# A change to a kernel

A Trainium2 kernel in raw Bass. Each change is traced through the code before it is run; then its result is given, and at the end why.

## The inputs

The reference program's inputs, by name, type and shape:

~~~text
x: float32 [1250, 768]
src: int32 [41250]
dst: int32 [41250]
L0_gnn_Wsrc: float32 [2, 768, 768]
L0_gnn_bsrc: float32 [2, 768]
L0_gnn_Wdst: float32 [2, 768, 768]
L0_gnn_bdst: float32 [2, 768]
L0_gnn_attn: float32 [2, 8, 96]
L0_gnn_ln_w: float32 [2, 768]
L0_gnn_ln_b: float32 [2, 768]
L0_gnn_on_w: float32 [768]
L0_gnn_on_b: float32 [768]
L0_mix_W_qkv: float32 [768, 2304]
L0_mix_b_qkv: float32 [2304]
L0_mix_W_out: float32 [768, 768]
L0_mix_b_out: float32 [768]
L0_ffn_in_weight: float32 [384, 768]
L0_ffn_in_bias: float32 [384]
L0_ffn_out_weight: float32 [384, 768]
~~~

## The kernel

This version passes the check below. Parts that the changes do not touch are left out, as marked.

~~~python
from contextlib import ExitStack, contextmanager
import concourse.bass as bass
from concourse import mybir
F32, BF16, I32 = mybir.dt.float32, mybir.dt.bfloat16, mybir.dt.int32
ALU, ACT, AX = mybir.AluOpType, mybir.ActivationFunctionType, mybir.AxisListType
P = 128
N, D, E = 1250, 768, 41250
LAYERS, H = 2, 8
HD = D // H
NT = -(-N // P)
FULL = N // P
LAST = N - FULL * P
KC = D // P
HALF = D // 2
# ... lines 15 to 25 left out
S = 32
# ... lines 27 to 37 left out
BANK = 512
# ... lines 39 to 57 left out
def allocator(nc, ctx):
    def sb(name, shape, dtype=F32):
        return ctx.enter_context(nc.sbuf_tensor(name, shape, dtype))
# ... lines 61 to 80 left out
class Norm:
# ... lines 82 to 94 left out
    def vector(self, dve, data, gain=None, offset=None):
        with dve.Fori(0, NT) as t:
            for half in range(2):
                dve.bn_stats(rows_of(self.stats, t * 2 + half),
                             rows_of(data[:, :, half * HALF:(half + 1) * HALF], t)).then_inc(self.stats_done, 1)
# ... lines 100 to 246 left out
def persistent(nc, sb):
    def dram(name, shape, dtype=F32):
        return nc.dram_tensor(name, shape, dtype).ap()
    return dict(
        nc=nc,
        ident=sb("ident", [P, P]),
# ... lines 253 to 281 left out
BANKS = 4
# ... lines 283 to 311 left out
def attend(layer, ahead, sums, table, local_rows, run_flags, src_index, dst_local, first_dst, still_first, block_of, sum_of,
           iota_row, split_of, ident, head_rows, quarter_mask, dst_rows, sems, nc, **_):
    with ExitStack() as ctx:
        def sb(name, shape, dtype=F32):
            return ctx.enter_context(nc.sbuf_tensor(f"{name}_{layer}", shape, dtype))
        def psum(name):
            return ctx.enter_context(nc.psum_tensor(f"{name}_{layer}", [P, BANK], F32))
# ... lines 319 to 335 left out
        turned = [psum(f"at_turned{c}") for c in range(BANKS)]
# ... lines 337 to 349 left out
        with nc.Block() as block:
# ... lines 351 to 393 left out
            def _(act):
                def bend(m, b, c, first=False):
# ... lines 396 to 398 left out
                    act.activation(relu[c][:], turned[chunk(b, c)][:], ACT.Relu, scale=attn_size[:, c:c + 1]).then_inc(bent, 1)
# ... lines 400 to 441 left out
            def _(pe):
                def turn_chunk(m, b, round, at, c):
# ... lines 444 to 447 left out
                    for j in range(G):
                        into = turned[chunk(b, c)][:, j * P:(j + 1) * P]
                        pe.matmul(into, dst_rows[:, bass.ds(at[j], 1), c * P:(c + 1) * P].rearrange("p o d -> p (o d)"),
                                  place[b][:, j * P:(j + 1) * P], start=True, stop=False)
                        last = pe.matmul(into, rows[b][:, j, c * P:(c + 1) * P], ident[:],
                                         is_transpose=True, start=False, stop=True)
                    last.then_inc(turned_done, 1)
                def turn_linear(m):
                    pe.wait_ge(linear_ready, m + 1)
                    pe.wait_ge(scanned, m * SCANS + (SCANS - 1))
                    pe.matmul(heads[:, 0:P], linear[:].rearrange("p j r -> p (j r)"), ident[:], is_transpose=True, start=True, stop=False)
# ... lines 459 to 468 left out
                def turn_back(m):
                    pe.wait_ge(weights_ready, m * EXPS + EXPS)
                    pe.wait_ge(scanned, m * SCANS + (SCANS + 3))
                    pe.transpose(back[:, 0:P], shifted[:], ident[:]).then_inc(turned_back, 1)
# ... lines 473 to 641 left out
assert CUT <= BANK
def load_and_mix(keep, x, src, dst, W_qkv, b_qkv, nodes_t, kv, wq, q_bias, wq_loaded, q_bias_loaded, nc, nodes, ident, iota_p, node_of, iota_row,
                 row_valid, head_mask, head_rows, quarter_mask, src_pad, dst_pad, unsorted, **_):
    with ExitStack() as ctx:
# ... lines 646 to 653 left out
        here, after, falls = sb("mx_here", [EP, ER]), sb("mx_after", [EP, ER]), sb("mx_falls", [EP, ER])
        count, ones = sb("mx_count", [EP, 1]), sb("mx_ones", [EP, P])
        shift = sb("mx_shift", [P, NT])
        turned = ctx.enter_context(nc.psum_tensor("mx_turned", [P, 2 * BANK], F32))
        key_ps = ctx.enter_context(nc.psum_tensor("mx_key_ps", [P, 2, BANK], F32))
        value_ps = ctx.enter_context(nc.psum_tensor("mx_value_ps", [P, 2, BANK], F32))
        kv_ps = ctx.enter_context(nc.psum_tensor("mx_kv_ps", [P, 2, BANK], F32))
        falls_ps = kv_ps[:, 0, BANK - 1:BANK]
# ... lines 662 to 670 left out
        with nc.Block() as block:
            @block.sync
            def _(sp):
# ... lines 674 to 676 left out
                def load_w(s):
                    for half in range(2):
                        at = (s + 1) * D + half * HALF
                        sp.dma_start(w[s][:, :, half * HALF:(half + 1) * HALF],
                                     W_qkv[:, at:at + HALF].rearrange("(c p) n -> p c n", p=P)).then_inc(w_loaded[s][half], 16)
# ... lines 682 to 694 left out
            def _(pool):
                pool.memset(ident[:], 0.0).then_inc(made, 1)
                pool.memset(row_valid[:], 1.0).then_inc(made, 1)
                pool.wait_ge(made, 2)
                pool.affine_select(out=ident[:], in_=ident[:], compare_op=ALU.not_equal, fill=1.0, base=0,
# ... lines 700 to 712 left out
            def _(act):
# ... lines 714 to 719 left out
                def copy_turned(t):
                    act.wait_ge(turned_done, t + 1)
                    act.activation(nodes_t[:, :, t * P:(t + 1) * P], turned[:, 0:D].rearrange("p (c n) -> p c n", c=KC), ACT.Copy).then_inc(turned_copied, 1)
# ... lines 723 to 745 left out
            def _(pe):
                def turn(t):
# ... lines 748 to 750 left out
                    for c in range(KC):
                        last = pe.transpose(turned[:, c * P:(c + 1) * P], nodes[:, t, c * P:(c + 1) * P], ident[:])
                    last.then_inc(turned_done, 1)
                def product(t, s, ps, taken, done):
                    if t:
                        pe.wait_ge(taken, t)
                    for half in range(2):
                        if t == 0:
                            pe.wait_ge(w_loaded[s][half], 16)
                        for c in range(KC):
                            last = pe.matmul(ps[:, half, 0:HALF], nodes_t[:, c, t * P:(t + 1) * P], w[s][:, c, half * HALF:(half + 1) * HALF],
# ... lines 762 to 789 left out
            def _(dve):
# ... lines 791 to 798 left out
                def measure(g):
                    first, n = PARTS[g]
                    dve.wait_ge(x_loaded[g], 16 if first + n <= FULL else 32)
                    for t in range(n):
                        for half in range(2):
                            dve.bn_stats(norms[g].stats[:, 2 * t + half, :], nodes[:, first + t, half * HALF:(half + 1) * HALF]).then_inc(stats_done, 1)
# ... lines 805 to 809 left out
                def make_masks():
                    dve.wait_ge(made, 4)
                    dve.tensor_reduce(head_mask[:], by_head(ident[:]), AX.XY, ALU.add).then_inc(masked, 1)
                    quarters = ident[:].rearrange("p (j a m) -> p j a m", j=QS, m=HM)[:, :, 0:HH, :]
# ... lines 814 to 824 left out
                def tile(t):
                    b = t % 2
                    dve.wait_ge(key_done, t + 1)
                    step(dve.tensor_tensor(key[:].rearrange("p (s d) -> p s d", s=2), key_ps[:, :, 0:HALF],
# ... lines 829 to 833 left out
                    for half in range(2):
                        at = D + half * HALF
                        step(dve.tensor_tensor(value[b][:, half * 3:half * 3 + 3, 0:P],
                                               value_ps[:, half, 0:HALF].rearrange("p (a d) -> p a d", a=3),
                                               kv_bias[:, at:at + HALF].rearrange("p (a d) -> p a d", a=3), ALU.add))
# ... lines 839 to 871 left out
def mix_queries_out_and_index(keep, ahead, Wsrc, W_qkv, nodes_t, kv, wq, q_bias, wq_loaded, q_bias_loaded, out_loads, x, dst, w_out, out_bias, offset, out_loaded, mixed_t, x_mix, nc, ident, iota_p, node_of, split_of, iota_row, src_index,
                      dst_local, first_dst, still_first, block_of, sum_of, src_pad, dst_pad, local_rows, global_rows, run_flags, block_list, **_):
    with ExitStack() as ctx:
        sb = allocator(nc, ctx)
        room = sb("mx_room", [P, 6 * BANK])
        total = [room[:, b * D:(b + 1) * D] for b in range(ROWS)]
        low, high, query = ([room[:, (2 * k + b) * BANK:(2 * k + b + 1) * BANK] for b in range(2)] for k in range(3))
        pair_kv, pair_sum = sb("mx_pair_kv", [P, PAIRS, P]), sb("mx_pair_sum", [P, PAIRS, P])
        den, minus_bias = sb("mx_den", [P, BANK]), sb("mx_minus_bias", [P, PAIRS])
        before = sb("ix_before", [1, 1])
# ... lines 882 to 901 left out
        banks = ctx.enter_context(nc.psum_tensor("mx_banks", [P, 8, BANK], F32))
# ... lines 903 to 915 left out
        with nc.Block() as block:
# ... lines 917 to 977 left out
            def _(pe):
                def tile(t, between=None):
# ... lines 980 to 982 left out
                    for half in range(2):
                        if half and between:
                            between()
                        for c in range(KC):
                            last = pe.matmul(out_ps[t % 2][:, half, 0:HALF], mixed_t[:, c, t * P:(t + 1) * P], w_out[:, c, half * HALF:(half + 1) * HALF],
# ... lines 988 to 1017 left out
                def turn_lists():
                    pe.wait_ge(cols_ready, 2)
                    for c in range(COLS):
                        for k, what in enumerate((rows[:, c, 0, :], local[:, c, :])):
                            pe.transpose(ps[:, 1 + k, c * P:(c + 1) * P], what, ident[:]).then_inc(summed, 1)
# ... lines 1023 to 1035 left out
            def _(dve):
# ... lines 1037 to 1049 left out
                def add_tile(t):
# ... lines 1051 to 1055 left out
                    dve.tensor_tensor(halves, out_ps[t % 2][:, :, 0:HALF], halves, ALU.add).then_inc(summed_up, 1)
# ... lines 1057 to 1248 left out
        pool, low = step.engine, kind * self.width
        high = low + self.parts[part][1]
        var, spread, rstd = self.var[:, low:high], self.spread[:, part + kind, low:high], self.rstd[:, part + kind, low:high]
        step(pool.tensor_scalar(var, spread, 1.0 / D, LN_EPS, ALU.mult, ALU.add))
        step(pool.tensor_tensor(rstd, var, self.exponent[:, low:high], ALU.pow))
        pool.sem_inc(self.rooted, 1)
class Settle:
    def __init__(self, nc, sb, psum, name, layer, sums, nodes, ident, ln_w, ln_b, norms, spare_ps=None, spared=0):
        self.spare_ps, self.spared = spare_ps, spared
        self.norms, self.parts = norms, norms.parts
        self.layer, self.sums, self.nodes, self.ident, self.ln_w, self.ln_b = layer, sums, nodes, ident, ln_w, ln_b
        self.gain, self.offset = sb(name + "_gain", [P, D]), sb(name + "_offset", [P, D])
        self.mean = [sb(f"{name}_mean{b}", [P, D]) for b in range(2)]
        self.bent = [sb(f"{name}_bent{b}", [P, D]) for b in range(2)]
        self.junk = sb(name + "_junk", [P, D])
        self.inverse = sb(name + "_inverse", [P, H])
        self.moved_ps = psum
        (self.loaded, self.moved, self.order, self.averaged, self.below, self.exp_done, self.lifted, self.settled, self.centred, self.squared,
         self.shrunk, self.finished) = (nc.alloc_semaphore(f"{name}_{s}") for s in (
             "loaded", "moved", "order", "averaged", "below", "exp_done", "lifted", "settled", "centred", "squared", "shrunk", "finished"))
    def target(self, t):
        return self.spare_ps if self.spare_ps is not None and t < self.spared and t % 2 else self.moved_ps
    def load(self, sp):
        sp.dma_start(self.gain[:], self.ln_w[self.layer:self.layer + 1, :].broadcast_to([P, D])).then_inc(self.loaded, 16)
        sp.dma_start(self.offset[:], self.ln_b[self.layer:self.layer + 1, :].broadcast_to([P, D])).then_inc(self.loaded, 16)
    def move(self, pe, t):
        if t >= (2 if self.spare_ps is not None and t < self.spared else 1):
            pe.wait_ge(self.averaged, t - 1 if self.spare_ps is not None and t < self.spared else t)
        for k in range(HH):
            for m in range(HM):
                for q in range(QS):
                    last = pe.matmul(self.target(t)[q * S:(q + 1) * S, k, m * HW:(m + 1) * HW], self.ident[:, m * S:(m + 1) * S],
                                     self.sums[:, q * NT + t, k * HW:(k + 1) * HW], start=True, stop=True)
        last.then_inc(self.moved, 1)
    def heads(self, ap):
        return ap.rearrange("p (k m d) -> p k m d", k=HH, m=HM)
    def take(self, step, t):
        dve = step.engine
        dve.wait_ge(self.moved, t + 1)
        if t:
            dve.wait_ge(self.averaged, t)
        inverse = self.inverse[:].rearrange("p (k m) -> p k m", k=HH)
        step(dve.tensor_scalar(inverse, self.target(t)[:, :, HD:HM * HW:HW], TINY, None, ALU.max))
        step(dve.reciprocal(inverse, inverse))
        if t > 1:
            dve.wait_ge(self.below, t - 1)
            dve.wait_ge(self.lifted, t - 1)
        dve.tensor_tensor(self.heads(self.mean[t % 2][:]), self.target(t)[:, :, 0:HM * HW].rearrange("p k (m d) -> p k m d", m=HM)[:, :, :, 0:HD],
                          inverse.unsqueeze(3).broadcast_to([P, HH, HM, HD]), ALU.mult).then_inc(self.averaged, 1)
    def bend(self, act, t):
        act.wait_ge(self.averaged, t + 1)
        if t > 1:
            act.wait_ge(self.settled, t - 1)
        act.activation(self.bent[t % 2][:], self.mean[t % 2][:], ACT.Relu, scale=-1.0).then_inc(self.below, 1)
        act.wait_ge(self.below, t + 1)
        act.activation(self.bent[t % 2][:], self.bent[t % 2][:], ACT.Exp, scale=-1.0).then_inc(self.exp_done, 1)
    def lift(self, dve, t):
        dve.wait_ge(self.averaged, t + 1)
        dve.scalar_tensor_tensor(self.nodes[:, t, :], self.mean[t % 2][:], 0.0, self.nodes[:, t, :], ALU.max, ALU.add).then_inc(self.lifted, 1)
    def add(self, dve, t):
        dve.wait_ge(self.exp_done, t + 1)
        dve.wait_ge(self.lifted, t + 1)
        dve.scalar_tensor_tensor(self.nodes[:, t, :], self.bent[t % 2][:], -1.0, self.nodes[:, t, :], ALU.add, ALU.add,
                                 accum_out=self.norms.total_of(t)).then_inc(self.settled, 1)
        dve.wait_ge(self.settled, t + 1)
        dve.tensor_scalar(self.norms.centre_of(t), self.norms.total_of(t), -1.0 / D, None, ALU.mult).then_inc(self.centred, 1)
    def square(self, act, t):
        act.wait_ge(self.centred, t + 1)
        if t:
            act.wait_ge(self.squared, t)
        act.activation(self.junk[:], self.nodes[:, t, :], ACT.Square, bias=self.norms.centre_of(t), accum_out=self.norms.spread_of(t)).then_inc(self.squared, 1)
    def shrink(self, dve, t):
        dve.wait_ge(self.squared, t + 1)
        dve.scalar_tensor_tensor(self.nodes[:, t, :], self.nodes[:, t, :], self.norms.centre_of(t), self.gain[:], ALU.add, ALU.mult).then_inc(self.shrunk, 1)
    def close(self, dve, t, total=None):
        dve.wait_ge(self.shrunk, t + 1)
        self.norms.ready(dve, t)
        dve.scalar_tensor_tensor(self.nodes[:, t, :], self.nodes[:, t, :], self.norms.rstd_of(t), self.offset[:], ALU.mult, ALU.add,
                                 accum_out=total).then_inc(self.finished, 1)
TURN_PARTS = ((0, 1), (1, 2), (3, 2), (5, 2), (7, 2), (9, 1))
# ... lines 1329 to 1334 stand in the diff
    return ap.rearrange("p (g x) -> p g x", x=H * QUAD)[:, :, half * H * QUAD // 2:(half + 1) * H * QUAD // 2]
def turnover(layer, ahead, Wsrc, bsrc, Wdst, bdst, attn, ln_w, ln_b, sums, dst_rows, worn, index_ready, place_ready, local_loaded, gathered, nc, ident, split_of, local_rows, nodes, table, head_mask,
             src_index, run_flags, global_rows, **_):
    with ExitStack() as ctx:
        sb = allocator(nc, ctx)
        name = f"pr{layer}"
        room = sums[:].rearrange("p s d -> p (s d)")[:, 0:KC * D]
        w_src, bias = ahead.w_src, [sb(f"{name}_b{s}", [P, D]) for s in range(2)]
        if layer:
            w_dst = room.rearrange("p (c n) -> p c n", c=KC)
            node_t = [sb(f"{name}_node_t{b}", [P, KC, P])[:] for b in range(2)]
        else:
            w_dst = sb(name + "_w_dst", [P, KC, D])[:]
            node_t = [turned_nodes(sums)[:, :, t * P:(t + 1) * P] for t in range(NT)]
        attn_lin, prod = sb(name + "_attn_lin", [P, D]), sb(name + "_prod", [P, D])
        src_row = [ahead.room[:, KC * D + b * TX:KC * D + (b + 1) * TX] for b in range(2)]
        parts = [sb(f"{name}_parts{b}", [P, SPLIT, D], BF16) for b in range(2)]
        turned = ctx.enter_context(nc.psum_tensor(name + "_turned", [P, 2 * BANK], F32))
        ps = [ctx.enter_context(nc.psum_tensor(f"{name}_ps{b}", [P, 2, BANK], F32)) for b in range(2)]
        moved_ps = ctx.enter_context(nc.psum_tensor(name + "_moved_ps", [P, 2, BANK], F32))
        (dst_w_loaded, attn_loaded, attn_ready, bias_loaded, turned_done, node_t_ready, product_done, product_taken, row_ready, order,
         split_ready, split_done, ones_made) = (nc.alloc_semaphore(f"{name}_{s}") for s in (
             "dst_w_loaded", "attn_loaded", "attn_ready", "bias_loaded", "turned_done", "node_t_ready", "product_done",
             "product_taken", "row_ready", "order", "split_ready", "split_done", "ones_made"))
        row_stored, parts_moved = ([nc.alloc_semaphore(f"{name}_{s}{b}") for b in range(2)] for s in ("row_stored", "parts_moved"))
        settle = Settle(nc, sb, moved_ps, f"se{layer}", layer - 1, sums, nodes, ident, ln_w, ln_b, RowNorms(nc, sb, name + "_norms", TURN_PARTS, 1), ps[1], 3) if layer else None
        dst_row = settle.junk if layer else sb(name + "_dst_row", [P, D])
        attn_rows_loaded, attn_turned, ends_loaded, fresh, rest_cleared, sums_cleared = (nc.alloc_semaphore(f"{name}_{s}") for s in (
            "attn_rows_loaded", "attn_turned", "ends_loaded", "fresh", "rest_cleared", "sums_cleared"))
        MOVES = QS * 16
        held = KC * D if layer else NT * D
        flat = sums[:].rearrange("p s d -> p (s d)")
        def buffer(i):
            return node_t[i % len(node_t)]
        with nc.Block() as block:
            @block.gpsimd
            def _(pool):
                for signal in worn:
                    pool.sem_clear(signal)
                pool.sem_inc(fresh, 1)
                step = Link(pool, settle.norms.order) if settle else None
                def scale(turn):
                    pool.wait_ge(settle.squared, sum(TURN_PARTS[turn]))
                    settle.norms.scales(step, turn)
                if settle:
                    step(pool.memset(settle.norms.exponent[:], -0.5))
                    scale(0)
                    scale(1)
                for c in range(KC):
                    pool.dma_start(ahead.attn_rows[c:c + 1, :], attn.rearrange("l h d -> (l h d)")[layer * D:(layer + 1) * D]
                                 .rearrange("(h c g r) -> c g h r", c=KC, g=HK // QUAD, r=QUAD)[c:c + 1]).then_inc(attn_rows_loaded, 16)
                for j in range(G):
                    quarter, first, last = slice(j * S, (j + 1) * S), 1 + j * NM * P, (j + 1) * NM * P
                    pool.dma_start(ahead.cont_b[quarter], run_flags[0:1, j, 0:1].broadcast_to([S, 1])).then_inc(ends_loaded, 16)
                    for k, at in enumerate((first, last)):
                        pool.dma_start(ahead.ends[quarter, k:k + 1], global_rows[at:at + 1].rearrange("(o e) -> o e", o=1).broadcast_to([S, 1])).then_inc(ends_loaded, 16)
                if settle:
                    for turn in range(2, TURNS - 1):
                        scale(turn)
                    pool.wait_ge(settle.moved, NT)
                    scale(TURNS - 1)
                pool.memset(flat[:, held:], 0.0).then_inc(rest_cleared, 1)
                for b in range(2):
                    pool.wait_ge(row_stored[b], 16 * NT // 2)
                pool.wait_ge(product_done, 2 * NT)
                pool.wait_ge(index_ready, UNROLL)
                for b in range(2):
                    for j in range(G):
                        pool.sem_inc(rest_cleared, 1)
                        pool.indirect_dma_start(ahead.rows[b][:, j, :], None, table,
                                                bass.IndirectOffsetOnAxis(ahead.index[b][:, j:j + 1], 0)).then_inc(gathered[b], 16)
                if settle:
                    pool.wait_ge(product_done, 4 * NT)
                    pool.memset(flat[:, 0:held], 0.0).then_inc(sums_cleared, 1)
                else:
                    for t in range(NT):
                        pool.wait_ge(product_done, 2 * (NT + t + 1))
                        pool.memset(node_t[t], 0.0).then_inc(sums_cleared, 1)
            @block.sync
            def _(sp):
# ... lines 1415 to 1426 left out
                if settle:
# ... lines 1428 to 1430 left out
                    load_w(w_dst, Wdst, dst_w_loaded)
                    for t in range(5, NT):
                        store(t)
                else:
                    load_w(w_dst, Wdst, dst_w_loaded)
# ... lines 1436 to 1449 left out
            def _(act):
                def copy_turned(i):
# ... lines 1452 to 1454 left out
                    act.activation(buffer(i), turned[:, 0:D].rearrange("p (c n) -> p c n", c=KC), ACT.Copy).then_inc(node_t_ready, 1)
# ... lines 1456 to 1466 left out
                    settle.bend(act, 0)
                    settle.square(act, 0)
                    settle.bend(act, 1)
                    for turn in range(TURNS):
                        first, second, third = (turned_in(turn + k) for k in range(3))
                        copy_turned(first[0])
                        if turn == 0:
                            scale_attn()
                        for t in second[1:2]:
                            settle.bend(act, t)
                        for t in first[1:2]:
                            copy_turned(t)
                        for t in second:
                            settle.square(act, t)
                        for t in third[0:1]:
                            settle.bend(act, t)
                    copy_turned(NT)
                else:
                    scale_attn()
                for t in range(NT):
                    if settle and t + 1 < NT:
                        copy_turned(NT + t + 1)
                    split(t)
                act.wait_ge(split_done, 2 * SPLIT * NT)
                for q in range(QS // 2, QS):
                    act.dma_start(dst_rows[:, NT - 1 + q * NT, :], parts[(NT - 1) % 2][q * S:(q + 1) * S, :, :]).then_inc(parts_moved[(NT - 1) % 2], 16)
            @block.tensor
            def _(pe):
                def turn_tile(i):
                    t = i % NT
                    if settle and i < NT:
                        pe.wait_ge(settle.finished, t + 1)
                    if i:
                        pe.wait_ge(node_t_ready, i)
                    for c in range(KC):
                        last = pe.transpose(turned[:, c * P:(c + 1) * P], nodes[:, t, c * P:(c + 1) * P], ident[:])
                    last.then_inc(turned_done, 1)
                def product(i, w, between=None):
                    if settle:
                        pe.wait_ge(node_t_ready, i + 1)
                    if i > 1:
                        pe.wait_ge(product_taken, i - 1)
                    if settle and i == 1:
                        pe.wait_ge(settle.averaged, settle.spared)
                    for half in range(2):
                        if half and between:
                            between()
                        for c in range(KC):
                            last = pe.matmul(ps[i % 2][:, half, 0:HALF], buffer(i)[:, c, :], w[:, c, half * HALF:(half + 1) * HALF],
                                             start=c == 0, stop=c == KC - 1)
                        last.then_inc(product_done, 1)
                def first_pass(turn):
                    coming = turned_in(turn)
                    turn_tile(coming[0])
                    if turn == 0:
                        settle.move(pe, MOVED_FIRST)
                        pe.wait_ge(ahead.w_loaded, 16 * (layer + 1))
                    for n, t in enumerate(coming):
                        def between():
                            if n == 0:
                                for u in coming[1:2]:
                                    turn_tile(u)
                                if turn + 1 == TURNS:
                                    turn_tile(NT)
                            if t + MOVED_FIRST + 1 < NT:
                                settle.move(pe, t + MOVED_FIRST + 1)
                        product(t, w_src, between)
                if settle:
                    for t in range(MOVED_FIRST):
                        settle.move(pe, t)
                    for turn in range(TURNS):
                        first_pass(turn)
                else:
                    pe.wait_ge(ahead.w_loaded, 16 * (layer + 1))
                    for t in range(NT):
                        product(t, w_src)
                pe.wait_ge(dst_w_loaded, 16)
                pe.wait_ge(attn_rows_loaded, 16 * KC)
                pe.transpose(moved_ps[:, 0, 0:KC], ahead.attn_rows[:], ident[0:KC, 0:KC]).then_inc(attn_turned, 1)
                for t in range(NT):
# ... lines 1547 to 1552 stand in the diff
                def add_bias(i, row, offset, ready=()):
                    for half in range(2):
                        heads = slice(half * H // 2, (half + 1) * H // 2)
                        dve.wait_ge(product_done, 2 * i + half + 1)
                        step(dve.tensor_tensor(by_head(row[:, 0:D])[:, heads], ps[i % 2][:, half, 0:HALF].rearrange("p (h g r) -> p h g r", h=H // 2, r=QUAD),
                                               offset[:, half * HALF:(half + 1) * HALF].rearrange("p (h g r) -> p h g r", h=H // 2, r=QUAD), ALU.add))
                        for signal in ready:
                            dve.sem_inc(signal, 1)
                    dve.sem_inc(product_taken, 1)
                def source(t):
                    row = src_row[t % 2]
                    if t > 1:
                        dve.wait_ge(row_stored[t % 2], 16 * (t // 2))
                    add_bias(t, row, bias[0])
                    step(dve.tensor_tensor(prod[:], row[:, 0:D], attn_lin[:], ALU.mult))
                    step(dve.tensor_reduce(row[:, D + 1::QUAD], by_head(prod[:]), AX.XY, ALU.add))
                    dve.sem_inc(row_ready, 1)
                def destination(t):
                    add_bias(NT + t, dst_row, bias[1], (split_ready,))
                    for s in range(SPLIT - 1):
                        for half in range(2):
                            dve.wait_ge(split_done, 2 * (SPLIT * t + s) + half + 1)
                            rest = heads_half(dst_row[:], half)
                            step(dve.tensor_tensor(rest, rest, heads_half(parts[t % 2][:, s, :], half), ALU.subtract))
                            dve.sem_inc(split_ready, 1)
                    dve.wait_ge(split_done, 2 * (SPLIT * t + SPLIT))
                def turn_attn():
                    size, sign, turned_attn = ahead.attn_size, ahead.attn_sign, moved_ps[:, 0, 0:KC]
                    dve.wait_ge(attn_turned, 1)
                    step(dve.tensor_scalar(size[:], turned_attn, -1.0, None, ALU.mult))
                    step(dve.tensor_tensor(size[:], turned_attn, size[:], ALU.max))
                    step(dve.tensor_scalar(sign[:], turned_attn, 0.0, None, ALU.is_ge))
                    step(dve.tensor_scalar(sign[:], sign[:], 2.0, -1.0, ALU.mult, ALU.add))
                    for from_, c in JOINED:
                        step(dve.tensor_tensor(ahead.pair_sign[:, c:c + 1], sign[:, from_:from_ + 1], sign[:, c:c + 1], ALU.mult))
                    for c in range(KC):
                        step(dve.tensor_scalar(ahead.sign_mask[:, c, :], head_mask[:], sign[:, c:c + 1], 1.0 - SLOPE, ALU.mult, ALU.mult))
                for b in range(2):
                    dve.memset(src_row[b][:, D:TX], 1.0).then_inc(ones_made, 1)
                dve.wait_ge(ones_made, 2)
                if settle:
                    def take(t):
                        settle.take(settling, t)
                        settle.lift(dve, t)
                    take(0)
                    take(1)
                    settle.add(dve, 0)
                    dve.wait_ge(settle.loaded, 32)
                    for turn in range(TURNS + 1):
                        behind, closing, coming, later = (turned_in(turn + k) for k in (-1, 0, 1, 2))
                        for t in closing:
                            settle.shrink(dve, t)
                            settle.close(dve, t)
                        for t in coming[1:2]:
                            take(t)
                        if turn == 1:
                            dve.wait_ge(bias_loaded, 32)
                            dve.wait_ge(attn_ready, 1)
                        for t in behind[0:1]:
                            source(t)
                        for t in coming:
                            settle.add(dve, t)
                        for t in behind[1:2]:
                            source(t)
                        for t in later[0:1]:
                            take(t)
                else:
                    dve.wait_ge(bias_loaded, 32)
                    dve.wait_ge(attn_ready, 1)
                    for t in range(NT):
                        source(t)
                destination(0)
                dve.wait_ge(fresh, 1)
                for b in range(UNROLL):
                    dve.tensor_copy(ahead.index[b][:], rows_of(src_index, b)).then_inc(index_ready, 1)
                destination(1)
                turn_attn()
                destination(2)
                for b in range(2):
                    dve.wait_ge(local_loaded[b], 16)
# ... lines 1633 to 1637 left out
def finish(on_w, in_weight, in_bias, out_weight, out, ln_w, ln_b, sums, nc, ident, nodes, x_mix, **_):
    with ExitStack() as ctx:
# ... lines 1640 to 1650 left out
        turned = ctx.enter_context(nc.psum_tensor("fi_turned", [P, 2 * BANK], F32))
        hidden_ps = [ctx.enter_context(nc.psum_tensor(f"fi_hidden_ps{b}", [P, BANK], F32)) for b in range(2)]
        out_ps = ctx.enter_context(nc.psum_tensor("fi_out_ps", [P, 2, BANK], F32))
        moved_ps = ctx.enter_context(nc.psum_tensor("fi_moved_ps", [P, 2, BANK], F32))
# ... lines 1655 to 1661 left out
        settle = Settle(nc, sb, moved_ps, "se", LAYERS - 1, sums, nodes, ident, ln_w, ln_b, norms, out_ps, AHEAD)
# ... lines 1663 to 1666 left out
        with nc.Block() as block:
# ... lines 1668 to 1699 left out
            def _(act):
# ... lines 1701 to 1715 left out
                def copy_turned(t):
# ... lines 1717 to 1719 left out
                    act.activation(node_t[t % 2][:], turned[:, 0:D].rearrange("p (c n) -> p c n", c=KC), ACT.Copy).then_inc(node_t_ready, 1)
# ... lines 1721 to 1726 left out
                def turn_weight(c):
                    act.wait_ge(w_turned, c + 1)
                    act.activation(w_in[:, :, c * P:(c + 1) * P], turned[:, 0:D].rearrange("p (c n) -> p c n", c=KC), ACT.Copy).then_inc(w_ready, 1)
# ... lines 1730 to 1763 left out
            def _(pe):
                def turn_node(t):
# ... lines 1766 to 1768 left out
                    for c in range(KC):
                        last = pe.transpose(turned[:, c * P:(c + 1) * P], nodes[:, t, c * P:(c + 1) * P], ident[:])
# ... lines 1771 to 1780 left out
                def put_out(t):
                    pe.wait_ge(hidden_ready, HC * (t + 1))
                    for half in range(2):
# ... lines 1784 to 1787 left out
                        for c in range(HC):
                            last = pe.matmul(out_ps[:, half, 0:HALF], hidden[t % 2][:, c, :], w_out[:, c, half * HALF:(half + 1) * HALF],
                                             start=c == 0, stop=c == HC - 1)
                        last.then_inc(out_done, 1)
                def turn_weights():
                    pe.wait_ge(w_in_loaded, 16)
                    for c in range(HC):
                        if c:
                            pe.wait_ge(w_ready, c)
                        for n in range(KC):
                            last = pe.transpose(turned[:, n * P:(n + 1) * P], w_in_rows[:, c, n * P:(n + 1) * P], ident[:])
# ... lines 1799 to 1823 left out
            def _(dve):
# ... lines 1825 to 1839 left out
                def add(t):
                    dve.wait_ge(node_ready, t + 1)
                    for half in range(2):
                        row = y[:, t, half * HALF:(half + 1) * HALF]
                        dve.wait_ge(out_done, 2 * t + half + 1)
                        dve.tensor_tensor(row, out_ps[:, half, 0:HALF], row, ALU.add).then_inc(added, 1)
# ... lines 1846 to 1887 left out
        sums = allocator(nc, ctx)("sums", [P, NS + G - 1, HH * HW])
# ... lines 1889 to 1920 left out
~~~

## The check

Each version is built for the chip and then run in the instruction-level simulator with its race detector on. The run must end, and the outputs must be finite and agree with the reference within bounds. A version can fail by a data race, a semaphore race, a deadlock, NaN or inf, wrong values, a read of memory that it has not written, or a refusal by the build. The simulator fills memory that was never written with NaN and refuses most reads of bytes that still belong to an earlier tile.

## Change 1, to the kernel above

~~~diff
--- before.py
+++ after.py
@@ -1329,6 +1329,7 @@
 TURNS = len(TURN_PARTS)
 MOVED_FIRST = sum(TURN_PARTS[1])
 assert sum(n for _, n in TURN_PARTS) == NT
+WARM = 12
 def turned_in(turn):
     return range(TURN_PARTS[turn][0], sum(TURN_PARTS[turn])) if 0 <= turn < TURNS else ()
 def heads_half(ap, half):
@@ -1547,6 +1548,8 @@
                     if settle and t + 1 < NT:
                         turn_tile(NT + t + 1)
                     product(NT + t, w_dst)
+                for n in range(WARM):
+                    pe.matmul(turned[:, n % 2 * BANK:n % 2 * BANK + HALF], buffer(2 * NT - 1)[:, 0, :], w_dst[:, 0, 0:HALF], start=True, stop=True)
             @block.vector
             def _(dve):
                 step, settling = Link(dve, order), Link(dve, settle.order) if settle else None
~~~

### Trace

1. Hunk one adds the constant `WARM = 12` at module level. Hunk two adds, at the end of `turnover`'s tensor program after the second-pass loop, twelve matmuls. They write `turned[:, 0:384]` or `turned[:, 512:896]`, read `buffer(2 * NT - 1)[:, 0, :]` and `w_dst[:, 0, 0:HALF]`, and touch no semaphore.

2. Shapes. N = 1250 gives NT = 10 and FULL = 9; D = 768, KC = 6, HALF = 384. `n % 2 * BANK` parses as `(n % 2) * 512`, so n = 0 writes columns 0 to 383 and n = 1 writes 512 to 895. `turned` is `[P, 2 * BANK]` fp32, so each output lies in one 2 KiB bank. The operands are [128, 128] and [128, 384] in SBUF, and the product is [128, 384]. These are legal for TensorE.

3. Does the write to `turned` collide with an ACT copy? With settle, `copy_turned(2*NT - 1)` reads `turned` and increments `node_t_ready`. The last `product(19)` runs `pe.wait_ge(node_t_ready, i + 1)`, which is 20. The copies are numbered 0 to 19, so the last one has finished before the first added matmul. Without settle, the printed tensor and scalar branches use no turn into `turned`. The destination closes. Each added matmul has `start=True, stop=True` and nothing reads the result; their mutual overwrites are in order on one queue, since the Trainium skill's TensorE page says matmuls start and complete in program order.

4. Are the operands already written? `buffer(19)` was read by `product(19)` immediately before, and `w_dst` was covered by `pe.wait_ge(dst_w_loaded, 16)` and the ten products. So no read of unwritten bytes arises on the way in.

5. Who overwrites them afterwards? For layer 1, `w_dst = room.rearrange(...)`, and `room` is `sums` viewed flat, columns 0 to KC*D = 4608. Thus `w_dst` is a view of `sums`, not a buffer of its own. The Pool program says `pool.wait_ge(product_done, 4 * NT)` and then `pool.memset(flat[:, 0:held], 0.0)`, with `held = KC * D`. That memset covers every byte of `w_dst`.

6. Counting `product_done`: each product increments twice, once per half. Products 0 to 9 give 20, product 10 brings 22, a middle one, 15, brings 32, and product 19 brings 40. The wait is for 40, so it is met by the last real matmul of product 19. In the passing version that is the final PE read of `w_dst`, so the count protects the memset. The twelve new matmuls are issued after that matmul and increment nothing.

7. Could another Pool wait delay the memset until they finish? The waits before it are `row_stored[b]`, `product_done` at 20, `index_ready`, scale waits on `squared` and `moved`, and Pool's waits for its own steps on `settle.norms.order`. Each is met by an event that does not depend on an added matmul. Pool's own earlier work may delay the memset in time but creates no dependency. So the memset of `flat[:, 0:4608]` and the PE reads of `w_dst[:, 0, 0:384]`, which are flat columns 0 to 383, are unordered.

8. Layer 0: `w_dst` is its own tensor there, so that operand is safe. But `node_t` holds ten views, `turned_nodes(sums)[:, :, t * P:(t + 1) * P]`, and `buffer(19)` is `node_t[9]`. The Pool loop waits `2 * (NT + t + 1)`: t = 0 waits 22, t = 5 waits 32, t = 9 waits 40, then does `pool.memset(node_t[t], 0.0)`. At t = 9 this writes exactly the tile that the added matmuls read as stationary operand. Again 40 comes from product 19 alone, so the clear and the reads are unordered. The Trainium skill's overview states that engines run in parallel and synchronize only through semaphores.

9. Does layer 1's stationary operand fail too? `node_t` has two separate SBUF buffers there, and `buffer(19)` is `node_t[1]`; no clear of it is printed. That operand closes.

10. Other effects. The results in `turned` are never consumed, and a zeroed operand would give finite numbers, so values are not the concern. No wait is added, so no deadlock or semaphore race follows. The lack of ordering against Pool's memset exists in both layers on every schedule, and layer 0 meets it first at `node_t[9]`. The forecast is a data race on `sums` memory between PE reads and a Pool write.

Verdict before the run: it fails with a data race (chance of passing: 4 in 100).

### Result

The version failed with a data race.

~~~text
RaceCondition: Single-core race (core 0)
WRITE(sums) without proper synchronization with prior op READ(sums) which is PE instruction #888, but this WRITE is only synchronized with PE instructions through #878.
Prior Instruction I-3391 :  PE Matmult out=[dt.float32@pr0_turned_set+512:[[1024, 128], [1, 384]]] in=[dt.float32@pr0_w_dst_set:[[4608, 128], [1, 384]], dt.float32@sums_set+1152:[[8342, 128], [1, 128]]] start_tensor_calc=True stop_tensor_calc=True tile_size=(128, 128) tile_position=(0, 0) 
Current Instruction I-2900 :  PL Memset wait:S[pr0_product_done]>=40 out=[dt.float32@sums_set+1152:[[8342, 128], [1280, 6], [1, 128]]] mode=Const constant=0  update:S[pr0_sums_cleared]++1
~~~

## Trying a fix

Step 8 found this in layer 0, step 5 its `w_dst` twin: Pool's memset I-2900 waits only for `pr0_product_done` 40, reaching PE #878; warm-up read #888 comes later. Operands nobody clears cure both layers without holding Pool's clear back; `ident` is one.

~~~diff
--- before.py
+++ after.py
@@ -1330,5 +1330,5 @@
 MOVED_FIRST = sum(TURN_PARTS[1])
 assert sum(n for _, n in TURN_PARTS) == NT
-WARM = 12
+WARM = 36
 def turned_in(turn):
     return range(TURN_PARTS[turn][0], sum(TURN_PARTS[turn])) if 0 <= turn < TURNS else ()
@@ -1550,5 +1550,5 @@
                     product(NT + t, w_dst)
                 for n in range(WARM):
-                    pe.matmul(turned[:, n % 2 * BANK:n % 2 * BANK + HALF], buffer(2 * NT - 1)[:, 0, :], w_dst[:, 0, 0:HALF], start=True, stop=True)
+                    pe.matmul(turned[:, n % 2 * BANK:n % 2 * BANK + P], ident[:], ident[:], start=True, stop=True)
             @block.vector
             def _(dve):
~~~

The added matmuls no longer read `sums`, so both clears meet only reads that `product_done` already covers. No printed line of this function or a later one writes `ident`. Thirty-six matmuls of 128 columns stream the same 4608 columns as twelve of 384. The remaining risk is the write to `turned`: its bank may be reused by the next block, which likely rests on an ordering at the block's end in left-out code. Chance of passing: 88 in 100.

The patched version passed the check.

The run confirms that with `ident[:]` as both operands the check passes in both layers; the patched version was not run on a chip. The patch cures the fault and adds no order. It gives up 384-column matmuls for 128-column ones. `WARM = 36` was not tested alone. The block-end ordering is a guess at left-out code. Another way, not run here, is a counted last matmul, with Pool's final waits raised by one.

## Why change 1 failed

A wait for at least a count orders only what precedes the increments it counts; the code and the message give this, and the Trainium skill's overview says engines synchronize only through semaphores. Before the change, the matmul that supplied the last count was also PE's last read of the cleared memory, so the count sufficed.

On a chip the memset could overtake the reads too, but their products land in `turned`, which no printed line reads afterwards in `turnover`. Harm to an output is therefore unclear, and was not run.

The trace in hindsight. The forecast was right. Step 8 decided it and holds. The layer 1 race of steps 5 to 7 follows from the code but was not shown by a run, since layer 0 stopped the check first. The patched version lacks it, because its added matmuls read `ident` alone.

To carry over. When instructions are appended on an engine after its last counted increment, find every engine that waits on that count before it overwrites what they read, or before it reads or overwrites what they write. Resolve views such as `node_t` to the tensor beneath them.
